# A change to a kernel

A Trainium2 kernel in raw Bass. Each change is traced through the code before it is run; then its result is given, and at the end why.

## The inputs

From the reference program:

~~~python
kernel_name = 'mk_gnn_ffn_d1_gnn_r32_15f210'
~~~

The reference program's inputs, by name, type and shape:

~~~text
x: float32 [256, 768]
src: int32 [8192]
dst: int32 [8192]
L0_gnn_W1: float32 [768, 6144]
L0_gnn_a_src1: float32 [8, 768]
L0_gnn_a_dst1: float32 [8, 768]
L0_gnn_b1: float32 [6144]
L0_gnn_W2: float32 [6144, 768]
L0_gnn_a_src2: float32 [1, 768]
L0_gnn_a_dst2: float32 [1, 768]
L0_gnn_b2: float32 [768]
L0_ffn_attn_q: float32 [4, 768, 768]
L0_ffn_attn_k: float32 [4, 768, 768]
L0_ffn_attn_v: float32 [4, 768, 768]
L0_ffn_attn_o: float32 [4, 768, 768]
L0_ffn_ffn_wi: float32 [4, 768, 96]
L0_ffn_ffn_wo: float32 [4, 96, 768]
L0_ffn_ln1: float32 [4, 768]
L0_ffn_ln2: float32 [4, 768]
L0_ffn_ln_f: float32 [768]
L0_ffn_rel_emb: float32 [32, 12]
L0_ffn_gate_w: float32 [2, 768, 8]
L0_ffn_moe_w1: float32 [2, 8, 768, 96]
L0_ffn_moe_w2: float32 [2, 8, 96, 768]
~~~

## The kernel

This version passes the check below. Parts that the changes do not touch are left out, as marked.

~~~python
from contextlib import ExitStack, contextmanager
import numpy as np
import concourse.bass as bass
from concourse import mybir
F32 = mybir.dt.float32
F32R = mybir.dt.float32r
BF16 = mybir.dt.bfloat16
I32 = mybir.dt.int32
ALU = mybir.AluOpType
ACT = mybir.ActivationFunctionType
AX = mybir.AxisListType.X
P = 128
N = 256
NB = N // P
D = 768
KC = D // P
HALF = D // 2
SLAB = KC * HALF
E = 8192
EC = E // P
GH = 8
L = 4
H = 12
DK = 64
F = 96
NE = 8
NBUCKET = 32
RING = 4
# ... lines 29 to 35 stand in the diff
BIG = 3e38
# ... lines 37 to 44 stand in the diff
        self.eng, self.sem, self.base, self.n = eng, sem, 0, 0
# ... lines 46 to 50 left out
    def loop(self, start, end, per):
        first = self.base + self.n
        with self.eng.Fori(start, end) as it:
            self.base, self.n = it * per + (first - start * per), 0
# ... lines 55 to 61 stand in the diff
            return ctx.enter_context(nc.sbuf_tensor(name, shape, dt))
        def sem(name):
            return ctx.enter_context(nc.semaphore(name))
        raw = sb("raw", [P, RING, SLAB])
        w_hi = sb("w_hi", [P, RING, SLAB], F32R)
        w_lo = sb("w_lo", [P, RING, SLAB], F32R)
        act_hi = sb("act_hi", [P, KC, N], F32R)
        act_lo = sb("act_lo", [P, KC, N], F32R)
# ... lines 70 to 73 left out
        ident = sb("ident", [P, P])
# ... lines 75 to 78 left out
        mv = sb("mv", [P, NB, 2])
# ... lines 80 to 88 stand in the diff
            def gsb(name, shape, dt=F32):
# ... lines 90 to 119 left out
        qT = sb("qT", [P, KC, N])
# ... lines 121 to 132 left out
        gel = qT[:, 0:2, :]
        hidc = qT[:, 2:4, :]
# ... lines 135 to 140 stand in the diff
        tied = sb("tied", [P, NB, NE, NE])
        rank = sb("rank", [P, NB, NE])
        gexp = sb("gexp", [P, NB, NE])
        gden = sb("gden", [P, NB])
        cw = sb("cw", [P, NB, NE])
        bank = [ctx.enter_context(nc.psum_tensor(f"bank{b}", [P, 512], F32)) for b in range(8)]
        dist_dram = nc.dram_tensor("dist_dram", (P, H, REL), F32, kind="Internal").ap()
        x_loaded = sem("x_loaded")
        small_loaded = sem("small_loaded")
        idx_loaded = sem("idx_loaded")
        raw_loaded = [sem(f"raw_loaded{r}") for r in range(RING)]
# ... lines 152 to 155 left out
        pool_const = sem("pool_const")
# ... lines 157 to 163 stand in the diff
        sq_ready = sem("sq_ready")
# ... lines 165 to 167 left out
        rms_row_ready = sem("rms_row_ready")
# ... lines 169 to 209 left out
        o_part = sem("o_part")
# ... lines 211 to 218 stand in the diff
        cw_ready = sem("cw_ready")
# ... lines 220 to 227 left out
        out_part = sem("out_part")
        final_ready = sem("final_ready")
        dve_step = sem("dve_step")
        xv = x.rearrange("(b p) d -> p b d", p=P)
# ... lines 232 to 238 stand in the diff
        def halves(b):
            return bank[b][:, :].rearrange("p (c n) -> p c n", c=2)
        def turned(c):
# ... lines 242 to 247 stand in the diff
        @block.sync
        def _(sp):
            sp.dma_start(res[:, :, :], xv).then_inc(x_loaded, 16)
            sp.dma_start(ident[:, :], ident_in).then_inc(x_loaded, 16)
            for r in range(RING):
# ... lines 253 to 264 stand in the diff
                load_pos(0, pos)
            with sp.Fori(0, L // 2) as it:
                for pos in range(AHEAD, PAIR_SLABS + AHEAD):
                    load_pos(it, pos)
            sp.wait_ge(final_ready, 2)
            sp.dma_start(ov, final[:, :, :]).then_inc(out_stored, 16)
            sp.wait_ge(out_stored, 16)
        @block.gpsimd
        def _(pool):
            pool.dma_start(idx_i[:, 0, :], src.rearrange("(p c) -> p c", p=P)).then_inc(idx_loaded, 16)
            pool.dma_start(idx_i[:, 1, :], dst.rearrange("(p c) -> p c", p=P)).then_inc(idx_loaded, 16)
# ... lines 276 to 279 left out
            def power(n):
                pool.wait_ge(rs_ready, n)
                nc.gpsimd.tensor_tensor(rs_out[:, :], rs_in[:, :], minus_half[:, :], ALU.pow)\
# ... lines 283 to 288 stand in the diff
            pool.dma_start(dist_dram.rearrange("p h r -> h p r"),
                           dist[:, :].unsqueeze(1).to_broadcast([H, P, REL])).then_inc(dist_stored, 16)
# ... lines 291 to 296 stand in the diff
            pool.wait_ge(agg2_full, 4)
            pool.wait_ge(dist_stored, 16)
            skew = bass.AP(tensor=dist_dram.tensor, offset=dist_dram.offset + P - 1,
# ... lines 300 to 310 stand in the diff
            act.dma_start(earlier[:, :, :], earlier_in.partition_broadcast(P)).then_inc(small_loaded, 16)
            def split(k, r, rows=P, n=SLAB, first=False):
                act.wait_ge(raw_loaded[r], 16 * (k + 1))
                if not first:
                    act.wait_ge(slab_used, k * 4 + (r - 3))
                nc.scalar.activation(w_hi[0:rows, r, 0:n], raw[0:rows, r, 0:n], ACT.Copy)\
                    .then_inc(hi_ready, 1)
            def split_pos(it, pos):
                split(it * (PAIR_SLABS // 4) + (GNN_SLABS // 4 + pos // 4), pos % 4, *slab_shape(pos))
# ... lines 320 to 327 left out
            def h_copy(i, g, slab, buf, b):
                half, tok = divmod(g, 2)
                if tok == 0:
                    act.wait_ge(h_part, i * 2 + (half + 1))
                else:
                    act.wait_ge(slab_used, slab + (half + 1))
                nc.scalar.activation(h_nat[:, buf, tok, cols(half)], bank[b][:, 0:HALF], ACT.Copy)\
                    .then_inc(h_ready, 1)
            def row_spread(i):
                act.wait_ge(alpha_ready, i + 1)
                nc.scalar.activation(srcrow[:, :, :],
                                     alpha[:, 0, :].unsqueeze(2).to_broadcast([P, NB, P]),
                                     ACT.Copy).then_inc(row_ready, 1)
# ... lines 341 to 345 left out
            def graph_pT(i):
                act.wait_ge(gpT_full, i + 1)
                nc.scalar.activation(gpT[:, :, :], halves(7), ACT.Copy).then_inc(gpT_ready, 1)
            def elu_bias(i, p):
# ... lines 350 to 352 left out
                for c in range(2):
                    col = i * KC + (2 * p + c)
                    nc.scalar.activation(elu_y[:, p % 2, c, :], halves(6 + p % 2)[:, c, :], ACT.Identity,
                                         bias=b1_sb[:, bass.ds(col, 1)]).then_inc(y_ready, 1)
# ... lines 357 to 373 left out
            def squares(m, g):
                half, tok = divmod(g, 2)
                act.wait_ge(res_ready, (m - 1) * 4 + (g + 1))
# ... lines 377 to 385 stand in the diff
                if row is not None:
                    act.wait_ge(rstd_ready, m + 2)
                    nc.scalar.activation(spread[:, :, :], rs_out[:, :].unsqueeze(2).to_broadcast([P, NB, P]),
                                         ACT.Copy).then_inc(spread_ready, 1)
                    act.wait_ge(row2_full, row)
                    nc.scalar.activation(rms_row[:, :], bank[3][:, 0:N], ACT.Copy).then_inc(rms_row_ready, 1)
# ... lines 392 to 400 left out
            nc.scalar.activation(dist[:, :], bank[0][0:H, 0:REL], ACT.Copy).then_inc(dist_ready, 1)
# ... lines 402 to 407 left out
            for b in range(NB):
                nc.scalar.activation(count[:, b, :], bank[2 + b][:, 0:N], ACT.Copy).then_inc(count_ready, 1)
# ... lines 410 to 447 left out
            def scores_exp(ly, hd):
                b = hd % PB
                act.wait_ge(max_ready, ly * H + (hd + 1))
# ... lines 451 to 454 left out
            def probT_copy(ly, hd):
                act.wait_ge(pT_full, ly * H + (hd + 1))
                if hd >= 2:
                    act.wait_ge(ctx_full, ly * (H // 2) + hd // 2)
                nc.scalar.activation(probT[:, hd % 2], halves(4 + hd % 2), ACT.Copy).then_inc(pT_ready, 1)
            def context_high(ly, j):
                act.wait_ge(ctx_full, ly * (H // 2) + (j + 1))
                nc.scalar.activation(hid_hi[:, j, :], bank[6 + j % 2][:, 0:N], ACT.Copy)\
                    .then_inc(ctx_hi_ready, 1)
            with act.Fori(0, L // 2) as it:
                for par in range(2):
                    ly = it * 2 + par
                    p0 = FIRST_POS[par]
# ... lines 468 to 471 left out
                    for g in range(4):
                        half, tok = divmod(g, 2)
                        if tok == 0:
                            act.wait_ge(v_part, ly * 2 + (half + 1))
                        else:
                            act.wait_ge(slab_used, pair_slab(it, p0 + 4 + half + 1))
                        nc.scalar.activation(v_nat[:, tok, cols(half)], bank[4 + g][:, 0:HALF], ACT.Copy,
# ... lines 479 to 487 stand in the diff
                        probT_copy(ly, hd)
                        if hd + 2 < H:
# ... lines 490 to 492 left out
                    context_high(ly, H // 2 - 1)
# ... lines 494 to 496 left out
                    norm_end(m + 1, ln2(ly), it * 3 + 3 if par == 1 else None)
                    if par == 0:
                        act.wait_ge(slab_used, pair_slab(it, WI_POS[0] + 1))
                        nc.scalar.activation(hid_hi[0:F, KC, :], bank[2][0:F, 0:N], ACT.Relu)\
                            .then_inc(base_hi_ready, 1)
# ... lines 502 to 507 stand in the diff
                    split_pos(it, p0 + 11)
# ... lines 509 to 511 left out
                    for b in range(NB):
                        nc.scalar.activation(cwx[:, b, :].rearrange("p (e f) -> p e f", e=NE),
                                             cw[:, b, :].unsqueeze(2).to_broadcast([P, NE, F]),
                                             ACT.Copy).then_inc(cwx_ready, 1)
# ... lines 516 to 521 left out
                    def expert_high(f):
                        act.wait_ge(weighted_ready, it * KC + (f + 1))
                        nc.scalar.activation(hid_hi[:, f, :], hidc[:, f % 2, :], ACT.Copy)\
                            .then_inc(m_hi_ready, 1)
# ... lines 526 to 537 stand in the diff
            squares(2 * L + 1, 3)
        @block.vector
        def _(dve):
# ... lines 541 to 543 left out
            def split(s, r, rows=P, n=SLAB):
# ... lines 545 to 551 stand in the diff
                for c in range(3 * half, 3 * half + 3):
                    dve.wait_ge(act_hi_ready, m * KC + (3 * half + (3 if c % 3 == 2 else 2)))
                    high = act_hi[:, c, :].bitcast(F32)
                    if weight is None:
                        ins = nc.vector.tensor_tensor(act_lo[:, c, :], turned(c), high, ALU.subtract)
# ... lines 557 to 564 left out
            def layernorm(t, to, n, done):
# ... lines 566 to 574 left out
                for g in range(4):
                    half, b = divmod(g, 2)
                    nc.vector.tensor_scalar(to[:, b, cols(half)], t[:, b, cols(half)], mv[:, b, 0:1],
                                            rs_out[:, b:b + 1], ALU.subtract, ALU.mult).then_inc(done, 1)
# ... lines 579 to 664 left out
            split(3, 3)
            for half in range(2):
                alphas(0, 0, half)
            split(4, 0)
            dve.wait_ge(count_ready, 2)
# ... lines 670 to 676 stand in the diff
            graph_norm(0)
            for half in range(2):
                alphas(1, 1, half)
            split(5, 1)
            with own.loop(0, (GH - 2) // 2, 2 * (2 + 2 + 3)) as it:
                for u in range(2):
                    i = it * 2 + u
                    elu_all(i)
# ... lines 685 to 691 stand in the diff
                    split(i * 4 + 9, 1)
# ... lines 693 to 699 stand in the diff
            for half in range(2):
                alphas(GH, 0, half)
            graph_max(GH)
            split_pos(0, 1)
            graph_norm(GH)
            for g in range(4):
                half, tok = divmod(g, 2)
# ... lines 707 to 715 left out
            def scores_max(ly, hd):
                b = hd % PB
                dve.wait_ge(s_full, ly * H + (hd + 1))
                dve.wait_ge(bias_loaded, 32)
                if hd >= PB:
                    dve.wait_ge(pT_full, ly * H + (hd - PB + 1))
# ... lines 722 to 729 left out
            def scores_norm(ly, hd):
                b = hd % PB
                dve.wait_ge(exp_ready, ly * (2 * H) + (2 * hd + 2))
# ... lines 733 to 737 left out
            def context_low(ly, j):
                dve.wait_ge(ctx_hi_ready, ly * (H // 2) + (j + 1))
# ... lines 740 to 746 stand in the diff
                    t = res[:, tok, cols(half)]
                    if scale:
                        ins = nc.vector.scalar_tensor_tensor(t, bank[g][:, 0:HALF], rs_out[:, tok:tok + 1], t,
                                                             ALU.mult, ALU.add)
# ... lines 751 to 758 stand in the diff
            def gate_weights(it):
                dve.wait_ge(logit_full, it + 1)
                for b in range(NB):
                    ins = nc.vector.tensor_scalar(lg[:, b, :], bank[6][:, b * NE:(b + 1) * NE],
# ... lines 763 to 775 left out
                nc.vector.tensor_tensor(lg[:, :, :], lg[:, :, :],
                                        lmax[:, :].unsqueeze(2).to_broadcast([P, NB, NE]),
                                        ALU.subtract).then_inc(lmax_ready, 1)
# ... lines 779 to 788 left out
            dense = 1 + H + 1
            with own.loop(0, L // 2, 2 * dense + 11) as it:
                for par in range(2):
                    ly = it * 2 + par
# ... lines 793 to 803 stand in the diff
                                dve.wait_ge(slab_used, pair_slab(it, p0 + half + 1))
                            n = 3 * half + c
                            t = qT if n < 6 else kT
# ... lines 807 to 818 stand in the diff
                        scores_norm(ly, hd)
                        if hd + 3 < H:
# ... lines 821 to 823 left out
                    context_low(ly, H // 2 - 1)
                    split_pos(it, p0 + 8)
# ... lines 826 to 833 stand in the diff
                        dve.wait_ge(base_hi_ready, ly + 1)
# ... lines 835 to 841 stand in the diff
                        continue
                    dve.wait_ge(slab_used, pair_slab(it, WI_POS[1] + 1))
                    dve.wait_ge(rms_row_ready, it * 3 + 3)
                    nc.vector.scalar_tensor_tensor(base[0:F, :], bank[2][0:F, 0:N], 0.0, rms_row[0:F, :],
# ... lines 846 to 850 left out
                    def expert_scaled(f):
                        if f % 3 < 2:
                            dve.wait_ge(m_part, it * 4 + (f // 3 * 2 + f % 3 + 1))
                        else:
                            dve.wait_ge(slab_used, pair_slab(it, W1_POS + f // 3 + 1))
# ... lines 856 to 858 left out
                                                ALU.mult).then_inc(scaled_ready, 1)
# ... lines 860 to 866 stand in the diff
                        if f >= 2:
# ... lines 868 to 870 left out
                            .then_inc(weighted_ready, 1)
# ... lines 872 to 889 stand in the diff
                                                        lnf_sb[:, :], ALU.mult, ALU.mult))
# ... lines 891 to 893 left out
        def _(pe):
            def split3(to, a_hi, a_lo, b_hi, b_lo, start, stop):
                nc.tensor.matmul(to, a_hi, b_hi, start=start, stop=False)
                nc.tensor.matmul(to, a_hi, b_lo, start=False, stop=False)
                return nc.tensor.matmul(to, a_lo, b_hi, start=False, stop=stop)
            def part(t, r, c, a, b, width=HALF):
                return t[:, r, c * width + a:c * width + b]
            def by_tokens(g, r, a_hi, a_lo, to, start=True, stop=True, ready=None):
                tok = slice(g % 2 * P, (g % 2 + 1) * P)
# ... lines 903 to 909 left out
            def by_features(to, r, a, b, width=HALF, ready=None, chunks=range(KC)):
                for c in chunks:
                    if ready is not None:
                        ready(c)
                    last = split3(to, part(w_hi, r, c, a, b, width), part(w_lo, r, c, a, b, width),
                                  act_hi[:, c, :], act_lo[:, c, :], c == 0, c == KC - 1)
                return last
            def turn_half(m, half, t):
                for c in range(3 * half, 3 * half + 3):
                    for b in range(NB):
                        last = nc.tensor.transpose(turned(c)[:, b * P:(b + 1) * P],
                                                   t[:, b, c * P:(c + 1) * P], ident[:, :])
                last.then_inc(nxT_full, 1)
# ... lines 923 to 933 stand in the diff
                    last.then_inc(slab_used if tok else h_part, 1)
                    if g == 0 and after_first is not None:
                        after_first()
            def source_row(i, wait_y=True):
                pe.wait_ge(row_ready, i + 1)
                if not (isinstance(i, int) and i == 0) and wait_y:
                    pe.wait_ge(y_ready, i * 6 - 2)
                for b in range(NB):
                    last = nc.tensor.transpose(bank[7][:, b * P:(b + 1) * P], srcrow[:, b, :], ident[:, :])
                last.then_inc(row_full, 1)
            def turn_weights(i):
                pe.wait_ge(gp_ready, i + 1)
                for s in range(NB):
                    for d in range(NB):
                        last = nc.tensor.transpose(halves(7)[:, s, d * P:(d + 1) * P],
                                                   e_sb[:, d, s * P:(s + 1) * P], ident[:, :])
                last.then_inc(gpT_full, 1)
            def aggregate(i, buf):
                pe.wait_ge(gpT_ready, i + 1)
                for p in range(3):
                    if p == 2:
                        pe.wait_ge(y_ready, i * 6 + 2)
                    for c in range(2):
                        for s in range(NB):
                            last = nc.tensor.matmul(halves(6 + p % 2)[:, c, :],
# ... lines 959 to 969 stand in the diff
                    if tok:
                        last.then_inc(slab_used, 1)
                    elif last_head:
                        last.then_inc(h_part, 1)
                    if g == 1 and between is not None:
                        between()
# ... lines 976 to 979 left out
            pe.wait_ge(x_loaded, 32)
# ... lines 981 to 991 stand in the diff
                    for k in range(4):
# ... lines 993 to 996 left out
                    last.then_inc(onehot_used, 1)
# ... lines 998 to 1004 stand in the diff
                nc.tensor.matmul(bank[b][:, 0:HALF], zeros[:, 0:P], zeros[:, 0:HALF], start=True, stop=False)
            turn_weights(0)
            with pe.Fori(0, (GH - 2) // 2) as it:
# ... lines 1008 to 1020 stand in the diff
# ... lines 1021 to 1026 left out
            def scores(ly, j):
                for b in range(2):
                    hd = 2 * j + b
                    rows = slice(b * DK, (b + 1) * DK)
                    if hd >= 4:
                        pe.wait_ge(max_ready, ly * H + (hd - 3))
                    for qb in range(NB):
                        last = nc.tensor.matmul(halves(2 * (j % 2) + b)[:, qb, :],
                                                qT[rows, j, qb * P:(qb + 1) * P], kT[rows, j, :],
                                                start=True, stop=True)
                    last.then_inc(s_full, 1)
            def turn_probs(ly, hd):
                pe.wait_ge(p_ready, ly * H + (hd + 1))
                if hd >= 2:
                    pe.wait_ge(pT_ready, ly * H + (hd - 1))
# ... lines 1042 to 1046 left out
            def context(ly, j):
                if j >= 2:
                    pe.wait_ge(ctx_lo_ready, ly * (H // 2) + (j - 1))
                for b in range(2):
                    hd = 2 * j + b
                    pe.wait_ge(pT_ready, ly * H + (hd + 1))
# ... lines 1053 to 1057 left out
            def row_of_rms(value):
                pe.wait_ge(spread_ready, value)
                for b in range(NB):
                    last = nc.tensor.transpose(bank[3][:, b * P:(b + 1) * P], spread[:, b, :], ident[:, :])
                last.then_inc(row2_full, 1)
            turn_tokens(1, 0)
            with pe.Fori(0, L // 2) as it:
                for par in range(2):
                    ly = it * 2 + par
# ... lines 1067 to 1074 stand in the diff
                    for n in (1, 2):
                        by_features(bank[n][:, 0:N], r, n * P, (n + 1) * P, chunks=early)
                    for n in range(3):
                        last = by_features(bank[n][:, 0:N], r, n * P, (n + 1) * P, chunks=late,
                                           ready=low(m) if n == 0 else None)
                        last.then_inc(slab_used if n == 2 else qk_part, 1)
                        if n == 0:
                            row_of_rms(it * 3 + (par + 1))
# ... lines 1083 to 1089 stand in the diff
                            pe.wait_ge(qk_ready, ly * 12 + (n - 3))
                        last = by_features(bank[n % 4][:, 0:N], (p0 + half) % RING, c * P, (c + 1) * P)
                        last.then_inc(slab_used if c == 2 else qk_part, 1)
# ... lines 1093 to 1099 stand in the diff
                    scores(ly, 0)
# ... lines 1101 to 1155 stand in the diff
                                    for b in range(NB):
                                        last = nc.tensor.transpose(
                                            halves(4 + k // 2)[:, k % 2, b * P:(b + 1) * P],
                                            cwx[:, b, k * P:(k + 1) * P], ident[:, :])
# ... lines 1160 to 1166 stand in the diff
                    for g in range(4):
                        half, tok = divmod(g, 2)
                        ts = slice(tok * P, (tok + 1) * P)
                        to = bank[g][:, 0:HALF]
                        if g == 3:
                            turn_tokens(m + 2, 0)
                        last = split3(to, hid_hi[0:F, KC, ts], hid_lo[0:F, KC, ts], w_hi[0:F, wo, cols(half)],
                                      w_lo[0:F, wo, cols(half)], True, par == 0)
                        if par == 1:
                            ready = (lambda k: pe.wait_ge(m_lo_ready, it * KC + (k + 1))) if g == 0 else None
                            last = by_tokens(g, (W2_POS + half) % RING, hid_hi, hid_lo, to, start=False,
                                             ready=ready)
                        if tok == 0:
                            last.then_inc(out_part, 1)
                        elif par == 1:
                            last.then_inc(slab_used, 1 + half)
                        else:
                            last.then_inc(slab_used if half else out_part, 1)
def kernel(x, src, dst, **w):
# ... lines 1186 to 1190 left out
    def g(name):
        return np.asarray(w[name])
    slabs = np.zeros((SLABS, P, SLAB), np.float32)
    at = 0
    def put(t):
        nonlocal at
        slabs[at:at + len(t), :t.shape[1], :t.shape[2]] = t
        at += len(t)
    W1, W2 = g("L0_gnn_W1"), g("L0_gnn_W2")
    put(columns(W1[:, :D]))
    put(columns(W1[:, D:2 * D]))
    for i in range(GH):
        if i + 2 < GH:
            put(columns(W1[:, (i + 2) * D:(i + 3) * D]))
        put(columns(W2[i * D:(i + 1) * D]))
# ... lines 1206 to 1212 stand in the diff
            put(columns(g("L0_ffn_moe_w2")[m].reshape(NE * F, D)))
        put(g("L0_ffn_ffn_wo")[ly][None])
    far = np.abs(np.arange(-(N - 1), N))
    starts = list(range(1, 8)) + [int(np.ceil(8 * 2 ** (k / 2))) for k in range(8)]
    bucket = sum((far >= s).astype(np.int64) for s in starts) + 16 * (np.arange(-(N - 1), N) > 0)
    buckets = (np.arange(NBUCKET)[:, None] == bucket[None]).astype(np.float32)
    arrays = {
        "x": np.asarray(x), "src": np.asarray(src), "dst": np.asarray(dst), "slabs": slabs,
        "avec": np.stack([g("L0_gnn_a_src1"), g("L0_gnn_a_dst1")], axis=1),
        "a2": np.concatenate([g("L0_gnn_a_src2"), g("L0_gnn_a_dst2")]),
        "b1c": g("L0_gnn_b1").reshape(GH * KC, P).T,
        "b2": g("L0_gnn_b2"),
# ... lines 1225 to 1231 stand in the diff
        "buckets": buckets,
        "earlier": np.tril(np.ones((NE, NE), np.float32), -1),
# ... lines 1234 to 1244 left out
~~~

## The check

Each version is built for the chip and then run in the instruction-level simulator with its race detector on. The run must end, and the outputs must be finite and agree with the reference within bounds. A version can fail by a data race, a semaphore race, a deadlock, NaN or inf, wrong values, a read of memory that it has not written, or a refusal by the build. The simulator fills memory that was never written with NaN and refuses most reads of bytes that still belong to an earlier tile. The race detector takes semaphore waits and drains, with what follows from them, as order. Queue order serves between TensorE's matmuls and transposes, except in the row-tile case below; on another engine it does not order a compute instruction's write after an earlier compute instruction's read, whatever the distance. It also counts as data races, when nothing orders them, two engines on one PSUM bank and 32-partition quadrant, reads included; two matmuls from different row tiles of one tiling mode into one bank and quadrant; and two Pool instructions in which different Q7 cores both read or both write the same 16 partitions, the cores being counted from each operand's start partition. A wait on an engine's compute instruction covers its earlier compute instructions. Most reads of SBUF or PSUM bytes last written under another tensor's name are refused, padding included.

## Change 1, to the kernel above

~~~diff
--- before.py
+++ after.py
@@ -29,7 +29,6 @@
 GNN_SLABS = 4 * GH
 PAIR_SLABS = 24
 SLABS = GNN_SLABS + L // 2 * PAIR_SLABS + 2
-WI_COLS = KC * F
 REL = 2 * N - 1
 BW = REL - P + 1
 MASKED = -1e30
@@ -37,8 +36,10 @@
 FIRST_POS = (0, 10)
 WI_POS = (8, 18)
 WO_POS = (9, 23)
+WI_WIDTH = (F, F + NE)
 W1_POS, W2_POS = 19, 21
 AHEAD = 2
+POOL_SPLITS = ((7, 10, 11), (17, 20, 21, 22, 24, 25))
 PB = 4
 class Chain:
     def __init__(self, eng, sem):
@@ -55,7 +56,7 @@
             yield it
             assert self.n == per, (self.n, per)
         self.base, self.n = first + (end - start) * per, 0
-def build(nc, x, src, dst, slabs, avec, a2, b1c, b2, ln1c, ln2c, lnf, gate, rel, ident_in,
+def build(nc, x, src, dst, slabs, avec, a2, b1c, b2, ln1c, ln2c, lnf, rel, ident_in,
           iota_in, buckets_in, earlier_in, out):
     with ExitStack() as ctx:
         def sb(name, shape, dt=F32):
@@ -80,9 +81,6 @@
         b1_sb = sb("b1_sb", [P, GH * KC])
         ln1_sb = sb("ln1_sb", [P, (L + 1) * KC])
         ln2_sb = sb("ln2_sb", [P, L * KC])
-        gate_sb = sb("gate_sb", [P, L // 2 * KC * NE])
-        gate_hi = sb("gate_hi", [P, KC * NE], F32R)
-        gate_lo = sb("gate_lo", [P, KC * NE], F32R)
         earlier = sb("earlier", [P, NE, NE])
         holds = sb("holds", [P, H + 1])
         with ExitStack() as gctx:
@@ -135,6 +133,7 @@
         base = qT[:, 4, :]
         scaled = kT[:, 0:2, :]
         cwx = v_nat
+        logitT = qT[:, 5, :]
         lg = sb("lg", [P, NB, NE])
         lmax = sb("lmax", [P, NB])
         above = sb("above", [P, NB, NE, NE])
@@ -157,7 +156,7 @@
         rs_ready = sem("rs_ready")
         rstd_ready = sem("rstd_ready")
         hi_ready = sem("hi_ready")
-        lo_ready = sem("lo_ready")
+        lo_ready = [sem(f"lo_ready{r}") for r in range(RING)]
         slab_used = sem("slab_used")
         nx_ready = sem("nx_ready")
         res_ready = sem("res_ready")
@@ -211,8 +210,7 @@
         base_ready = sem("base_ready")
         base_hi_ready = sem("base_hi_ready")
         base_lo_ready = sem("base_lo_ready")
-        gate_hi_ready = sem("gate_hi_ready")
-        gate_lo_ready = sem("gate_lo_ready")
+        logitT_ready = sem("logitT_ready")
         logit_full = sem("logit_full")
         lmax_ready = sem("lmax_ready")
         gexp2_ready = sem("gexp2_ready")
@@ -232,7 +230,7 @@
         ov = out.rearrange("(b p) d -> p b d", p=P)
         def slab_shape(pos):
             if pos in WI_POS:
-                return P, KC * F
+                return P, KC * WI_WIDTH[WI_POS.index(pos)]
             if pos in WO_POS:
                 return F, D
             return P, SLAB
@@ -242,6 +240,8 @@
             return halves(4 + 2 * (c // 3) + c % 3 // 2)[:, c % 3 % 2, :]
         def cols(half):
             return slice(half * HALF, (half + 1) * HALF)
+        def pair_round(it, pos):
+            return it * (PAIR_SLABS // RING) + (GNN_SLABS // RING + pos // RING + 1)
         def pair_slab(it, pos):
             return it * PAIR_SLABS + (GNN_SLABS + pos)
         block = ctx.enter_context(nc.Block())
@@ -253,12 +253,12 @@
                 sp.dma_start(raw[:, r, :], slabs[r]).then_inc(raw_loaded[r], 16)
             with sp.Fori(1, GH) as k:
                 for r in range(RING):
-                    sp.wait_ge(lo_ready, k * 4 + (r - 3))
+                    sp.wait_ge(lo_ready[r], k)
                     sp.dma_start(raw[:, r, :], slabs[k * 4 + r]).then_inc(raw_loaded[r], 16)
             def load_pos(it, pos):
                 rows, n = slab_shape(pos)
                 r = pos % RING
-                sp.wait_ge(lo_ready, pair_slab(it, pos - 3))
+                sp.wait_ge(lo_ready[r], pair_round(it, pos) - 1)
                 sp.dma_start(raw[0:rows, r, 0:n], slabs[pair_slab(it, pos), 0:rows, 0:n])\
                     .then_inc(raw_loaded[r], 16)
             for pos in range(AHEAD):
@@ -283,6 +283,13 @@
                     .then_inc(rstd_ready, 1)
             def head_vectors(i, source):
                 pool.dma_start(av[:, :, :], source.partition_broadcast(P)).then_inc(av_loaded, 16)
+            def split(k, r, hi, rows=P, n=SLAB):
+                pool.wait_ge(hi_ready, hi)
+                nc.gpsimd.tensor_tensor(w_lo[0:rows, r, 0:n], raw[0:rows, r, 0:n],
+                                        w_hi[0:rows, r, 0:n].bitcast(F32), ALU.subtract)\
+                    .then_inc(lo_ready[r], 1)
+            def split_pos(it, pos):
+                split(pair_round(it, pos), pos % RING, pair_slab(it, pos + 1), *slab_shape(pos))
             power(1)
             head_vectors(0, avec[0])
             pool.wait_ge(dist_ready, 1)
@@ -291,6 +298,7 @@
             with pool.Fori(1, GH) as i:
                 pool.wait_ge(alpha_ready, i)
                 head_vectors(i, avec[i])
+                split(i + 1, 3, i * 4 + 4)
             pool.wait_ge(alpha_ready, GH)
             head_vectors(GH, a2)
             power(2)
@@ -300,11 +308,21 @@
                            ap=[[H * REL - 1, P], [REL, H], [1, BW]])
             pool.dma_start(bias[:, :, :], skew).then_inc(bias_loaded, 16)
             pool.dma_start(lnf_sb[:, :], lnf.partition_broadcast(P)).then_inc(bias_loaded, 16)
-            with pool.Fori(0, 2 * L + 1) as n:
-                power(n + 3)
+            power(3)
+            with pool.Fori(0, L // 2) as it:
+                for par in range(2):
+                    for pos in POOL_SPLITS[par][:2]:
+                        split_pos(it, pos)
+                    power(it * 4 + (2 * par + 4))
+                    if par == 0:
+                        power(it * 4 + 5)
+                    for pos in POOL_SPLITS[par][2:]:
+                        split_pos(it, pos)
+                    if par == 1:
+                        power(it * 4 + 7)
         @block.scalar
         def _(act):
-            for t, s_ in ((b1_sb, b1c), (ln1_sb, ln1c), (ln2_sb, ln2c), (gate_sb, gate),
+            for t, s_ in ((b1_sb, b1c), (ln1_sb, ln1c), (ln2_sb, ln2c),
                           (rel_sb, rel), (buckets, buckets_in)):
                 act.dma_start(t[:, :], s_).then_inc(small_loaded, 16)
             act.dma_start(b2_sb[:, :], b2.partition_broadcast(P)).then_inc(small_loaded, 16)
@@ -377,9 +395,10 @@
                 nc.scalar.activation(v_nat[:, tok, cols(half)], res[:, tok, cols(half)], ACT.Square,
                                      accum_out=ssq4[:, tok, half:half + 1]).then_inc(sq_ready, 1)
             def norm_begin(m, weight):
-                for g in range(3):
-                    squares(m, g)
+                squares(m, 0)
+                squares(m, 1)
                 act_high(m, 0, weight)
+                squares(m, 2)
             def norm_end(m, weight, row=None):
                 squares(m, 3)
                 act_high(m, 1, weight)
@@ -479,9 +498,6 @@
                                              scale=rs_out[:, tok:tok + 1]).then_inc(v_ready, 1)
                         if g == 0 or g == 2:
                             split_pos(it, p0 + 6 + half)
-                    if par == 1:
-                        nc.scalar.activation(gate_hi[:, :], gate_sb[:, bass.ds(it * (KC * NE), KC * NE)],
-                                             ACT.Copy).then_inc(gate_hi_ready, 1)
                     scores_exp(ly, 0)
                     scores_exp(ly, 1)
                     for hd in range(H):
@@ -502,6 +518,9 @@
                         split_pos(it, p0 + 11)
                         norm_begin(m + 2, ln1(ly + 1))
                         continue
+                    act.wait_ge(slab_used, pair_slab(it, WI_POS[1] + 1))
+                    nc.scalar.activation(logitT[F:F + NE, :], bank[2][F:F + NE, 0:N], ACT.Copy)\
+                        .then_inc(logitT_ready, 1)
                     act.wait_ge(base_ready, it + 1)
                     nc.scalar.activation(hid_hi[0:F, KC, :], base[0:F, :], ACT.Copy)\
                         .then_inc(base_hi_ready, 1)
@@ -526,12 +545,11 @@
                     expert_gelu(0)
                     expert_gelu(1)
                     split_pos(it, p0 + 12)
+                    split_pos(it, p0 + 13)
                     for f in range(KC):
                         expert_high(f)
                         if f + 2 < KC:
                             expert_gelu(f + 2)
-                        if f == 2:
-                            split_pos(it, p0 + 13)
                     split_pos(it, PAIR_SLABS)
                     split_pos(it, PAIR_SLABS + 1)
                     norm_begin(m + 2, ln1(ly + 1))
@@ -545,7 +563,7 @@
                 dve.wait_ge(hi_ready, s + 1)
                 nc.vector.tensor_tensor(w_lo[0:rows, r, 0:n], raw[0:rows, r, 0:n],
                                         w_hi[0:rows, r, 0:n].bitcast(F32), ALU.subtract)\
-                    .then_inc(lo_ready, 1)
+                    .then_inc(lo_ready[r], 1)
             def split_pos(it, pos):
                 split(pair_slab(it, pos), pos % 4, *slab_shape(pos))
             def act_low(m, half, weight=None):
@@ -670,7 +688,7 @@
             own.link(nc.vector.tensor_scalar(mask[:, :, :], count[:, :, :], 0.0, MASKED, ALU.is_equal,
                                              ALU.mult))
             graph_max(0)
-            dve.wait_ge(small_loaded, 8 * 16)
+            dve.wait_ge(small_loaded, 7 * 16)
             for b in range(NB):
                 ins = nc.vector.tensor_tensor(res[:, b, :], res[:, b, :], b2_sb[:, :], ALU.add)
             own.link(ins)
@@ -685,7 +703,6 @@
                     split(i * 4 + 6, 2)
                     graph_max(i + 1)
                     alphas(i + 2, u, 0)
-                    split(i * 4 + 7, 3)
                     graph_norm(i + 1)
                     split(i * 4 + 8, 0)
                     alphas(i + 2, u, 1)
@@ -693,7 +710,6 @@
             elu_all(GH - 2)
             split(GNN_SLABS - 2, 2)
             graph_max(GH - 1)
-            split(GNN_SLABS - 1, 3)
             graph_norm(GH - 1)
             elu_all(GH - 1)
             split_pos(0, 0)
@@ -740,7 +756,7 @@
                 nc.vector.tensor_tensor(hid_lo[:, j, :], bank[6 + j % 2][:, 0:N],
                                         hid_hi[:, j, :].bitcast(F32), ALU.subtract)\
                     .then_inc(ctx_lo_ready, 1)
-            def add_blocks(m, weight, announced, between=None, scale=False):
+            def add_blocks(m, weight, announced, scale=False):
                 for g, (full, value) in enumerate(announced):
                     half, tok = divmod(g, 2)
                     dve.wait_ge(full, value)
@@ -751,8 +767,6 @@
                     else:
                         ins = nc.vector.tensor_tensor(t, bank[g][:, 0:HALF], t, ALU.add)
                     ins.then_inc(res_ready, 1)
-                    if g == 1 and between is not None:
-                        between()
                     if g == 2:
                         act_low(m, 0, weight)
                 rms_start(m)
@@ -793,11 +807,11 @@
                     p0 = FIRST_POS[par]
                     m = it * 4 + (2 * par + 1)
                     act_low(m, 1, ln1(ly))
+                    dve.wait_ge(rms_row_ready, it * 3 + (par + 1))
                     for half in range(4):
-                        split_pos(it, p0 + 2 + half)
-                        if half == 0:
-                            dve.wait_ge(rms_row_ready, it * 3 + (par + 1))
                         for c in range(3):
+                            if c == 2:
+                                split_pos(it, p0 + 2 + half)
                             if c < 2:
                                 dve.wait_ge(qk_part, ly * 8 + (2 * half + c + 1))
                             else:
@@ -807,12 +821,6 @@
                             nc.vector.tensor_tensor(t[:, n % 6, :], bank[n % 4][:, 0:N], rms_row[:, :],
                                                     ALU.mult).then_inc(qk_ready, 1)
                     split_pos(it, p0 + 6)
-                    split_pos(it, p0 + 7)
-                    if par == 1:
-                        dve.wait_ge(gate_hi_ready, it + 1)
-                        nc.vector.tensor_tensor(gate_lo[:, :], gate_sb[:, bass.ds(it * (KC * NE), KC * NE)],
-                                                gate_hi[:, :].bitcast(F32), ALU.subtract)\
-                            .then_inc(gate_lo_ready, 1)
                     for hd in range(3):
                         scores_max(ly, hd)
                     for hd in range(H):
@@ -826,8 +834,7 @@
                     split_pos(it, p0 + 9)
                     add_blocks(m + 1, ln2(ly),
                                [(o_part, ly * 2 + 1), (slab_used, pair_slab(it, p0 + 7)),
-                                (o_part, ly * 2 + 2), (slab_used, pair_slab(it, p0 + 8))],
-                               lambda: split_pos(it, p0 + 10))
+                                (o_part, ly * 2 + 2), (slab_used, pair_slab(it, p0 + 8))])
                     act_low(m + 1, 1, ln2(ly))
                     dve.wait_ge(rstd_ready, m + 3)
                     if par == 0:
@@ -835,7 +842,6 @@
                         nc.vector.scalar_tensor_tensor(hid_lo[0:F, KC, :], bank[2][0:F, 0:N], 0.0,
                                                        hid_hi[0:F, KC, :].bitcast(F32), ALU.max, ALU.subtract)\
                             .then_inc(base_lo_ready, 1)
-                        split_pos(it, p0 + 11)
                         add_blocks(m + 2, ln1(ly + 1),
                                    [(out_part, it * 5 + 1), (out_part, it * 5 + 2), (out_part, it * 5 + 3),
                                     (slab_used, pair_slab(it, WO_POS[0] + 1))], scale=True)
@@ -860,7 +866,6 @@
                     gate_weights(it)
                     expert_scaled(0)
                     expert_scaled(1)
-                    split_pos(it, p0 + 11)
                     for f in range(KC):
                         dve.wait_ge(cwT_full, it * 3 + (f // 2 + 1))
                         dve.wait_ge(gelu_ready, it * KC + (f + 1))
@@ -872,18 +877,14 @@
                         if f + 2 < KC:
                             expert_scaled(f + 2)
                         if f == 0:
-                            split_pos(it, p0 + 12)
+                            split_pos(it, p0 + 13)
                         dve.wait_ge(m_hi_ready, it * KC + (f + 1))
                         nc.vector.tensor_tensor(hid_lo[:, f, :], hidc[:, f % 2, :],
                                                 hid_hi[:, f, :].bitcast(F32), ALU.subtract)\
                             .then_inc(m_lo_ready, 1)
-                        if f == 2:
-                            split_pos(it, p0 + 13)
-                    split_pos(it, PAIR_SLABS)
                     add_blocks(m + 2, ln1(ly + 1),
                                [(out_part, it * 5 + 4), (slab_used, pair_slab(it, W2_POS + 1)),
-                                (out_part, it * 5 + 5), (slab_used, pair_slab(it, WO_POS[1] + 1))],
-                               lambda: split_pos(it, PAIR_SLABS + 1))
+                                (out_part, it * 5 + 5), (slab_used, pair_slab(it, WO_POS[1] + 1))])
             dve.wait_ge(rstd_ready, 2 * L + 3)
             for b in range(NB):
                 own.link(nc.vector.scalar_tensor_tensor(final[:, b, :], res[:, b, :], rs_out[:, b:b + 1],
@@ -923,11 +924,11 @@
             def turn_tokens(m, half):
                 pe.wait_ge(res_ready, (m - 1) * 4 + (2 * half + 2))
                 turn_half(m, half, res)
-            def features(i, slab, r, after_first=None):
+            def features(i, rnd, r, after_first=None):
                 for g in range(4):
                     half, tok = divmod(g, 2)
                     if tok == 0:
-                        pe.wait_ge(lo_ready, slab + (half + 1))
+                        pe.wait_ge(lo_ready[r + half], rnd)
                     if g >= 2 or not (isinstance(i, int) and i == 0):
                         pe.wait_ge(h_ready, i * 4 + (g - 1))
                     last = by_tokens(g, r + half, act_hi, act_lo, bank[4 + g % 2][:, 0:HALF])
@@ -959,11 +960,11 @@
                                                     h_nat[:, buf, s, (2 * p + c) * P:(2 * p + c + 1) * P],
                                                     gpT[:, s, :], start=s == 0, stop=s == NB - 1)
                     last.then_inc(agg_full, 1)
-            def second_features(i, slab, r, last_head=False, between=None):
+            def second_features(i, rnd, r, last_head=False, between=None):
                 for g in range(4):
                     half, tok = divmod(g, 2)
                     if tok == 0:
-                        pe.wait_ge(lo_ready, slab + (half + 1))
+                        pe.wait_ge(lo_ready[r + half], rnd)
                     ready = (lambda c: pe.wait_ge(hid_lo_ready, i * 3 + (c // 2 + 1))) if g == 0 else None
                     last = by_tokens(g, r + half, hid_hi, hid_lo, bank[g][:, 0:HALF], start=False,
                                      stop=last_head, ready=ready)
@@ -981,11 +982,11 @@
             for half in range(2):
                 pe.wait_ge(nx_ready, 2 * half + 2)
                 turn_half(0, half, h_nat[:, 0])
-            pe.wait_ge(small_loaded, 8 * 16)
+            pe.wait_ge(small_loaded, 7 * 16)
             nc.tensor.matmul(bank[0][0:H, 0:REL], rel_sb[:, :], buckets[:, :], start=True, stop=True)\
                 .then_inc(dist_full, 1)
             pe.wait_ge(act_lo_ready, KC)
-            features(0, 0, 0)
+            features(0, 1, 0)
             with pe.Fori(0, EC // 8) as c:
                 for side in range(2):
                     pe.wait_ge(onehot_ready, c * 2 + (side + 1))
@@ -998,7 +999,7 @@
             for b in range(NB):
                 last = nc.tensor.matmul(bank[2 + b][:, 0:N], zeros[:, 0:P], zeros[:, 0:N], start=False, stop=True)
             last.then_inc(count_full, 1)
-            features(1, 2, 2, after_first=lambda: source_row(0))
+            features(1, 1, 2, after_first=lambda: source_row(0))
             pe.wait_ge(dist_ready, 1)
             pe.wait_ge(count_ready, 2)
             for b in range(4):
@@ -1008,13 +1009,13 @@
                 for u in range(2):
                     i = it * 2 + u
                     aggregate(i, u)
-                    features(i + 2, i * 4 + 4, 0, after_first=lambda: source_row(i + 1))
-                    second_features(i, i * 4 + 6, 2, between=lambda: turn_weights(i + 1))
+                    features(i + 2, i + 2, 0, after_first=lambda: source_row(i + 1))
+                    second_features(i, i + 2, 2, between=lambda: turn_weights(i + 1))
             aggregate(GH - 2, 0)
             source_row(GH - 1)
-            second_features(GH - 2, GNN_SLABS - 4, 0, between=lambda: turn_weights(GH - 1))
+            second_features(GH - 2, GH, 0, between=lambda: turn_weights(GH - 1))
             aggregate(GH - 1, 1)
-            second_features(GH - 1, GNN_SLABS - 2, 2, last_head=True)
+            second_features(GH - 1, GH, 2, last_head=True)
             source_row(GH)
             turn_weights(GH)
             pe.wait_ge(gpT_ready, GH + 1)
@@ -1067,8 +1068,10 @@
                     p0 = FIRST_POS[par]
                     m = it * 4 + (2 * par + 1)
                     early, late = range(0, 3), range(3, KC)
+                    def low_part(pos):
+                        pe.wait_ge(lo_ready[pos % RING], pair_round(it, pos))
                     low = lambda m_: lambda k: pe.wait_ge(act_lo_ready, m_ * KC + (k + 1))
-                    pe.wait_ge(lo_ready, pair_slab(it, p0 + 1))
+                    low_part(p0)
                     r = p0 % RING
                     by_features(bank[0][:, 0:N], r, 0, P, ready=low(m), chunks=early)
                     turn_tokens(m, 1)
@@ -1083,7 +1086,7 @@
                     for n in range(3, 12):
                         half, c = divmod(n, 3)
                         if c == 0:
-                            pe.wait_ge(lo_ready, pair_slab(it, p0 + half + 1))
+                            low_part(p0 + half)
                         if n == 3:
                             pe.wait_ge(rms_row_ready, it * 3 + (par + 1))
                         else:
@@ -1093,7 +1096,7 @@
                     for g in range(4):
                         half, tok = divmod(g, 2)
                         if tok == 0:
-                            pe.wait_ge(lo_ready, pair_slab(it, p0 + 4 + half + 1))
+                            low_part(p0 + 4 + half)
                         last = by_tokens(g, (p0 + 4 + half) % RING, act_hi, act_lo, bank[4 + g][:, 0:HALF])
                         last.then_inc(slab_used if tok else v_part, 1)
                     pe.wait_ge(qk_ready, ly * 12 + 12)
@@ -1101,55 +1104,55 @@
                     scores(ly, 1)
                     pe.wait_ge(v_ready, ly * 4 + 4)
                     for j in range(H // 2):
+                        if j + 2 < H // 2:
+                            scores(ly, j + 2)
                         turn_probs(ly, 2 * j)
                         turn_probs(ly, 2 * j + 1)
-                        if j + 2 < H // 2:
-                            scores(ly, j + 2)
                         context(ly, j)
                     for g in range(4):
                         half, tok = divmod(g, 2)
                         if tok == 0:
-                            pe.wait_ge(lo_ready, pair_slab(it, p0 + 6 + half + 1))
+                            low_part(p0 + 6 + half)
                         if g == 3:
                             turn_tokens(m + 1, 0)
                         ready = (lambda k: pe.wait_ge(ctx_lo_ready, ly * KC + (k + 1))) if g == 0 else None
                         last = by_tokens(g, (p0 + 6 + half) % RING, hid_hi, hid_lo, bank[g][:, 0:HALF],
                                          ready=ready)
                         last.then_inc(slab_used if tok else o_part, 1)
-                    pe.wait_ge(lo_ready, pair_slab(it, WI_POS[par] + 1))
+                    low_part(WI_POS[par])
                     wi = WI_POS[par] % RING
                     pe.wait_ge(res_ready, m * 4 + 3)
-                    by_features(bank[2][0:F, 0:N], wi, 0, F, width=F, ready=low(m + 1), chunks=early)
+                    width = WI_WIDTH[par]
+                    by_features(bank[2][0:width, 0:N], wi, 0, width, width=width, ready=low(m + 1), chunks=early)
                     turn_tokens(m + 1, 1)
                     if par == 1:
-                        pe.wait_ge(lo_ready, pair_slab(it, W1_POS + 1))
+                        low_part(W1_POS)
                         for f in range(2):
                             by_features(bank[f][:, 0:N], W1_POS % RING, f * P, (f + 1) * P, chunks=early)
-                    by_features(bank[2][0:F, 0:N], wi, 0, F, width=F, ready=low(m + 1), chunks=late)\
+                    by_features(bank[2][0:width, 0:N], wi, 0, width, width=width, ready=low(m + 1), chunks=late)\
                         .then_inc(slab_used, 1)
                     if par == 1:
-                        pe.wait_ge(gate_lo_ready, it + 1)
-                        for tok in range(NB):
-                            for c in range(KC):
-                                ts = slice(tok * P, (tok + 1) * P)
-                                gs = slice(c * NE, (c + 1) * NE)
-                                last = split3(bank[6][:, tok * NE:(tok + 1) * NE], act_hi[:, c, ts],
-                                              act_lo[:, c, ts], gate_hi[:, gs], gate_lo[:, gs],
-                                              c == 0, c == KC - 1)
-                        last.then_inc(logit_full, 1)
                         row_of_rms(it * 3 + 3)
                         for f in range(KC):
                             half, c = divmod(f, 3)
+                            if f == 1:
+                                pe.wait_ge(logitT_ready, it + 1)
                             if f == 2:
                                 pe.wait_ge(base_ready, it + 1)
                             if f == 3:
-                                pe.wait_ge(lo_ready, pair_slab(it, W1_POS + 2))
+                                low_part(W1_POS + 1)
                                 pe.wait_ge(rms_row_ready, it * 3 + 3)
                             if f >= 4:
                                 pe.wait_ge(scaled_ready, it * KC + (f - 3))
                             last = by_features(bank[f % 4][:, 0:N], (W1_POS + half) % RING, c * P, (c + 1) * P,
                                                chunks=late if f < 2 else range(KC))
                             last.then_inc(slab_used if c == 2 else m_part, 1)
+                            if f == 1:
+                                for b in range(NB):
+                                    last = nc.tensor.transpose(bank[6][:, b * NE:(b + 1) * NE],
+                                                               logitT[F:F + NE, b * P:(b + 1) * P],
+                                                               ident[F:F + NE, F:F + NE])
+                                last.then_inc(logit_full, 1)
                             if f == 3:
                                 pe.wait_ge(cwx_ready, it * 2 + 2)
                                 for k in range(KC):
@@ -1160,7 +1163,7 @@
                                     if k % 2 == 1:
                                         last.then_inc(cwT_full, 1)
                     pe.wait_ge(base_lo_ready, ly + 1)
-                    pe.wait_ge(lo_ready, pair_slab(it, WO_POS[par] + 1))
+                    low_part(WO_POS[par])
                     if par == 1:
                         pe.wait_ge(scaled_ready, it * KC + KC)
                     wo = WO_POS[par] % RING
@@ -1206,7 +1209,10 @@
     for ly in range(L):
         for name in "qkvo":
             put(columns(g("L0_ffn_attn_" + name)[ly]))
-        put(g("L0_ffn_ffn_wi")[ly].reshape(KC, P, F).transpose(1, 0, 2).reshape(1, P, KC * F))
+        wi = g("L0_ffn_ffn_wi")[ly]
+        if ly % 2:
+            wi = np.concatenate([wi, g("L0_ffn_gate_w")[ly // 2]], axis=1)
+        put(wi.reshape(KC, P, -1).transpose(1, 0, 2).reshape(1, P, -1))
         if ly % 2:
             m = ly // 2
             put(columns(g("L0_ffn_moe_w1")[m].transpose(1, 0, 2).reshape(D, NE * F)))
@@ -1225,7 +1231,6 @@
         "ln1c": np.concatenate([g("L0_ffn_ln1").reshape(-1), g("L0_ffn_ln_f")]).reshape(-1, P).T,
         "ln2c": g("L0_ffn_ln2").reshape(L * KC, P).T,
         "lnf": g("L0_ffn_ln_f"),
-        "gate": g("L0_ffn_gate_w").reshape(L // 2, KC, P, NE).transpose(2, 0, 1, 3).reshape(P, -1),
         "rel": g("L0_ffn_rel_emb"),
         "ident": np.eye(P, dtype=np.float32),
         "iota": np.arange(N, dtype=np.float32),
~~~

### Trace

1. Hunks in order.
- Constants: `WI_COLS` goes; `WI_WIDTH = (96, 104)` and `POOL_SPLITS` come.
- `build` loses `gate`, `gate_sb`, `gate_hi` and `gate_lo`; `logitT = qT[:, 5, :]` is added.
- `lo_ready` becomes four semaphores, one per ring slot; `logitT_ready` replaces the two gate semaphores; `pair_round` is added.
- SP waits per slot. Pool gains `split`, writing `w_lo`, in the graph loop and the layer loop, and `power` is unrolled.
- ACT: one DMA fewer, `norm_begin` reordered, gate copy replaced by a `logitT` copy, split 23 earlier.
- DVE: splits removed or moved, `between` removed.
- PE: `features` and `second_features` take a round, `low_part` replaces total waits, scores move before the turns, and a 104-wide WI product plus a transpose into bank 6 replace the gate product.
- Host: the gate columns join WI on odd layers.

2. Does each slab get exactly one low split? Slot 3 of the graph: DVE does slab 3, and Pool `split(i + 1, 3, i * 4 + 4)` with i = 1..7 does 7, 11, ..., 31, exactly those DVE dropped. In a layer pair DVE does 2..6, 8, 9, 12..16, 18, 19, 23; Pool does 7, 10, 11, 17, 20, 21, 22, 24, 25. All of 2..25 are covered once; 0 and 1 come from `split_pos(0, 0)` and `split_pos(0, 1)`.

3. Are the rounds right? `pair_round(0, 0)` is 0 + 8 + 0 + 1 = 9, after eight graph rounds in each slot. SP waits for 8 before loading it. At it = 1, pos 2 waits for 14; pos 22 of it = 0 has round 8 + 5 + 1 = 14. Pool's `hi_ready` value for pos 7 is 32 + 8 = 40, the count after slab 39. These agree. Increments of one slot by DVE and then by Pool are ordered through SP's reload, ACT's split and `hi_ready`.

4. Could Pool block the head vectors? `head_vectors(3)` now follows the split of slab 11. The old DVE order put `alphas(3, ., 0)` before split 11 and the second half after it. ACT's row spread for head 3 needs `alpha_ready`; had the ACT split of slab 11 depended on the second half, the old order would already have stalled. Its slot needs slab 7 used, by `second_features(0)`, ahead of `features(3)` on PE. No cycle shows; ACT's exact graph order is left out.

5. Powers: 3, then 4 and 5 in the first layer, 6 and 7 in the second; at it = 1 they are 8, 9, 10, 11. That matches the old 3..11. Pos 20 precedes power 6, and its old DVE split preceded that `rms_start` too. Pos 25 needs slab 21 used, which comes at g = 1 of the final product, before power 7. No cycle here.

6. `scores(ly, j + 2)` before the turns: at j = 2, heads 8 and 9 need maxima of heads 4 and 5. `scores_max` of head 5 runs after norm of head 2 and needs `pT_full` for head 1, turned at j = 0. At j = 3, maxima 6 and 7 need turns through head 3, done at j = 1. It advances.

7. Bank 2 at width 104: DVE reads partitions 0-95 and ACT reads 96-103, so quadrants 0-2 and quadrant 3. The Trainium skill's PSUM page says different quadrants of one bank may be accessed together. Reuse at f = 2 waits `base_ready`, and f = 1 has already waited `logitT_ready`.

8. `logitT` is chunk 5 of `qT`; `gel`, `hidc` and `base` take 0..4. ACT writes rows 96-103 before PE transposes them with `ident[F:F + NE, F:F + NE]`. Both operands start at partition 96, which the TensorE page lists among legal row positions. The output is bank 6, columns 0-15; the earlier turned chunks there were consumed before the late `low(m + 1)` waits. `cwx_ready` precedes the later transposes into that bank.

9. `small_loaded`: five loop loads plus `b2_sb` plus `earlier` make 7, matching `7 * 16`. `norm_begin` squares block 2 after the first high half; DVE publishes `res_ready` for block 2 before its `act_low`, so no wait reverses.

10. Which PE reads of `w_lo` lost their wait with the shared counter? Slot waits exist for pos 0..9 by `p0 + ...`, WI, W1 (19 and 20), and WO through `low_part(WO_POS[par])`. The final product of an odd layer also reads W2: `by_tokens(g, (W2_POS + half) % RING, hid_hi, hid_lo, to, start=False, ready=ready)`, where W2_POS = 21. Its slots are 1 for half 0 and 2 for half 1.

11. What orders those reads? Before, `pe.wait_ge(lo_ready, pair_slab(it, WO_POS[par] + 1))` with WO at 23 needed all splits through 23, so 21 and 22 were included. Now `low_part(23)` waits only `lo_ready[3]` at round 14 for it = 0. DVE increments that, in `split_pos(it, p0 + 13)`. Slabs 21 and 22 are written by Pool, after power 6, incrementing `lo_ready[1]` and `lo_ready[2]`.

12. Might another wait carry the order?
- The other PE waits there are `base_lo_ready`, `scaled_ready` and `m_lo_ready`, all DVE. DVE's split 23 waits `hi_ready`, an ACT event: it proves `w_hi` of 21 and 22, and says nothing of Pool's `w_lo`.
- Does ACT's split 23 depend on Pool's 21 or 22? It waits `raw_loaded[3]` and slab 19 used. SP loaded 23 after `lo_ready[3]` of pos 19, a DVE split.
- SP waits for lo 21 only before loading pos 25, and for lo 22 only before it + 1, pos 2. ACT's split of 25 itself needs slab 21 used, so it comes after the read.
- Pool's split of 20, which PE does wait for, comes before 21 and 22 and covers neither.
- The body of `by_tokens` is partly left out, but it receives no `it` or round; its callers place slot waits outside.

13. The finding: Pool's writes of `w_lo[:, 1, :]` and `w_lo[:, 2, :]` are unordered against PE's reads at g = 0..3. With fast Pool timing the data might still be there, but the detector goes by waits, not luck.

14. Other Pool-made slabs briefly: 7 and 17 write banks 2 and 3, whose maxima are covered by `p_ready`, suggested by `turn_probs`; 10 is followed by `low(m)`; 11 by `rms_row_ready` and `qk_ready`; 20 has its own wait.

15. Weighing: counts, banks, the new transpose and the queue orders close on the printed lines. The missing slot waits for W2 do not, and exist on every schedule. The forecast is a data race on `w_lo` between Pool and TensorE in the first odd layer.

Verdict before the run: it fails with a data race (chance of passing: 5 in 100).

### Result

The version failed with a data race.

~~~text
RaceCondition: Single-core race (core 0)
READ(w_lo) without proper synchronization with prior op WRITE(w_lo) which is Pool instruction #41, but this READ is only synchronized with Pool instructions through #40.
Prior Instruction I-407 :  PL TensorTensor wait:S[hi_ready]>=R[Pool_tmp_404] out=[dt.float32r@w_lo_set+2304:[[9216, 128], [1, 2304]]] in=[dt.float32@raw_set+2304:[[9216, 128], [1, 2304]], dt.float32@w_hi_set+2304:[[9216, 128], [1, 2304]]] op=AluOpType.subtract  update:S[lo_ready1]++1
Current Instruction I-5650 :  PE Matmult out=[dt.float32@bank0_set:[[512, 128], [1, 384]]] in=[dt.float32r@w_lo_set+2304:[[9216, 128], [1, 384]], dt.float32r@hid_hi_set:[[1792, 128], [1, 128]]] start_tensor_calc=False stop_tensor_calc=False tile_size=(128, 128) tile_position=(0, 0) 
~~~

## Trying a fix

Steps 10 to 13 found it. Pool's I-407 writes `w_lo` at +2304, slot 1 (SLAB is 2304), and bumps `lo_ready1`; PE's I-5650 reads it into bank0, g = 0, ordered only through Pool #40. Slot 2 has the same gap at g = 2.

~~~diff
--- before.py
+++ after.py
@@ -1177,4 +1177,6 @@
                                       w_lo[0:F, wo, cols(half)], True, par == 0)
                         if par == 1:
+                            if tok == 0:
+                                low_part(W2_POS + half)
                             ready = (lambda k: pe.wait_ge(m_lo_ready, it * KC + (k + 1))) if g == 0 else None
                             last = by_tokens(g, (W2_POS + half) % RING, hid_hi, hid_lo, to, start=False,
~~~

`low_part(21)` and `low_part(22)` wait for round 14 + 6 * it in slots 1 and 2, which Pool's splits raise; g = 1 and g = 3 inherit them. Pool makes 21 and 22 before 24, 25 and power 7, so those waits need nothing from this product, and the next round in each slot needs the slab used first. The main risk is a fault elsewhere, in left-out lines or the new transpose, hidden until now. Chance of passing: 85 in 100.

The patched version passed the check.

The run confirms that both slot waits remove the race and that no second fault shows under the check; the patched version was not run on a chip. The patch cures the fault. It gives up only the unordered start of the W2 products and keeps the Pool splits and slot counts. The two waits could also stand beside `low_part(WO_POS[par])`, where slab 22 would be awaited earlier than its first read.

## Why change 1 failed

A wait on one slot's count orders only the writes that raise that count, and what comes before them. Before the change the single `lo_ready` total through WO's slab 23 took in slabs 21 and 22, because DVE did those splits in order. With four counts and those two splits on Pool, the wait on WO's slot takes in neither of them.

The Trainium skill's overview says engines run in parallel and synchronize only through semaphores, so a chip could multiply by an old low part (not run).

The trace in hindsight. The forecast was right, and steps 10 to 13 decided it. Step 10's "pos 0..9 by `p0 + ...`" is too wide: those waits reach 0..7 and 10..17, while 8 and 18 are WI, 9 and 23 are WO. Step 12's "The other PE waits there are `base_lo_ready`, `scaled_ready` and `m_lo_ready`" omits `res_ready` in `turn_tokens(m + 2, 0)` at g = 3, also a DVE event, so the finding stands. Step 4 rested on left-out ACT lines, step 12 on `by_tokens`' left-out body, step 14's `p_ready` on a guess. The patched version keeps the rest of the change, so the doubts in steps 4 to 9 close for the check.

To carry over. When one in-order counter is split by slot and some producers move to another engine, list every reader of each slot and find its own wait; a total wait may have covered slabs that its line never named.
